# A change to a kernel

A Trainium2 kernel in raw Bass. Each change is traced through the code before it is run; then its result is given, and at the end why.

## The inputs

From the reference program:

~~~python
kernel_name = 'mk_flamingo_gated_d1_seqx_r4_f5d648'
~~~

The reference program's inputs, by name, type and shape:

~~~text
x: float32 [4, 512, 256]
ctx_2048: float32 [4, 512, 512]
g_xattn: float32 [1]
g_ffn: float32 [1]
L0_xattn_w_qkv: float32 [768, 256]
L0_xattn_w_proj: float32 [256, 256]
L0_xattn_b_proj: float32 [256]
L0_ffn_router_w: float32 [256, 8]
L0_ffn_w1: float32 [8, 256, 1024]
L0_ffn_w2: float32 [8, 1024, 256]
L0_ffn_bias: float32 [1, 1, 256]
~~~

## The kernel

This version passes the check below. Parts that the changes do not touch are left out, as marked.

~~~python
from contextlib import ExitStack
import concourse.bass as bass
from concourse import mybir
ALU = mybir.AluOpType
ACT = mybir.ActivationFunctionType
F32 = mybir.dt.float32
F32R = mybir.dt.float32r
BF16 = mybir.dt.bfloat16
U32 = mybir.dt.uint32
I32 = mybir.dt.int32
AX_X = mybir.AxisListType.X
P = 128
B, T, C = 4, 512, 256
H, D = 16, 16
TC = 512
NKEY = TC + T
KT = NKEY // P
QT = T // P
G, HG = 4, 4
NGROUP = B * G
E, F, TOPK = 8, 1024, 2
EW = 32
NTOK = B * T
CAP = NTOK // E
SLOTS = TOPK * CAP
NSLOT = E * SLOTS
ROW = C + TOPK + 1
NPART = 3
PAIRS = [(0, 0), (0, 1), (0, 2), (1, 0), (1, 1), (2, 0)]
KROWS = len(PAIRS) * D
AROWS = KROWS + NPART
EPS = 1e-5
ROOT_SEED = 1597463007.0
NEWTON = 3
NORM_LINKS = 7 + 3 * NEWTON
NOBODY = 1 << 20
DROPPED = 1 << 16
SLOTS_PER_GROUP = 16
STEPS = NGROUP * SLOTS_PER_GROUP
PERIOD = G * SLOTS_PER_GROUP
LEAD = 24
TURN = PERIOD - LEAD
UNITS_AFTER = {B - 2: (2, 2, 2, 2, 2), B - 1: (2, 2, 2, 4, 4)}
NP = 4
# ... lines 45 to 69 left out
ROUTE_AT = {7: ["attn_t0"], 8: ["attn_t1"], 10: ["proj0"], 11: ["stats0"], 12: ["proj1"],
# ... lines 71 to 74 left out
LAST_EARLY = {STEPS - 23: "last_t0", STEPS - 19: "last_proj0", STEPS + 2: "last_proj_2", STEPS + 6: "last_proj_3"}
LAST_ROUTE_AT = {7: ["last_t1"], 8: ["last_proj1", "variance"] + ["newton"] * NEWTON + ["norm0", "norm1"],
                 9: ["last_x1_t"], 10: ["router", "router_t", "softmax", "top2", "expert_of", "ranks", "scatter"]}
SHARED = ("last_t0", "last_t1", "turn_out", "turn_max", "attn_t0", "attn_t1", "proj0", "proj1", "x1_t0", "x1_t1", "router", "router_t",
          "ranks")
TURNS = 2 * G + 9
class Tally:
    def __init__(self):
        self.n, self.reg, self.per = 0, None, 0
    def step(self, m=1):
        self.n += m
    def at(self, d=0):
        return self.n + d if self.reg is None else self.reg * self.per + (self.n + d)
    def begin(self, reg, per):
        self.reg, self.per, self.n0 = reg, per, self.n
    def end(self, turns):
        assert self.n - self.n0 == self.per, (self.n - self.n0, self.per)
        self.n, self.reg = self.n0 + self.per * turns, None
def build(nc, x_in, ctx_kT, ctx_v, g_x, g_f, w_qkvT, w_projT, b_proj, router_w, w1, w2, bias, out):
    stack = ExitStack()
    phase1 = ExitStack()
    phase2 = ExitStack()
    def sb(name, shape, dt, where=stack):
        return where.enter_context(nc.sbuf_tensor(name, shape, dt))
    def sem(name):
        return stack.enter_context(nc.semaphore(name))
    with stack:
# ... lines 102 to 108 left out
        tanh_g = sb("tanh_g", [P, 2], F32)
        b_row = sb("b_row", [P, C], F32)
        bias_row = sb("bias_row", [P, C], F32)
        x_sb = sb("x_sb", [P, B * QT, C], F32)
# ... lines 113 to 115 left out
        meanvar = sb("meanvar", [P, B * QT, 2], F32)
        rstd = sb("rstd", [P, B * QT], F32)
        var = sb("var", [P, B * QT], F32)
        held_p = sb("held_p", [P, 10], F32)
        held = sb("held", [P, 2], F32)
# ... lines 121 to 127 left out
        o_natT = sb("o_natT", [P, 2, T], F32, phase1)
        w_p = sb("w_p", [P, 2, C], F32, phase1)
        w_r = sb("w_r", [P, 2, EW], F32, phase1)
        lgT = sb("logits_T", [P, P], F32, phase1)
        xd = sb("xd", [P, QT, ROW], F32, phase1)
        x1T = sb("x1T", [P, 2, T], F32, phase1)
        rden = sb("rden", [P, QT, HG], F32, phase1)
        mx = sb("mx", [P, 2, SLOTS_PER_GROUP], F32, phase1)
        neg_m = sb("neg_m", [SLOTS_PER_GROUP, P], F32, phase1)
        neg_parts = sb("neg_parts", [SLOTS_PER_GROUP, NPART, P], BF16, phase1)
        lmax = sb("lmax", [P, QT], F32, phase1)
        lshift = sb("lshift", [P, QT, E], F32, phase1)
        lexp = sb("lexp", [P, QT, E], F32, phase1)
# ... lines 141 to 146 left out
        hot_sum = sb("hot_sum", [P, TOPK * E], F32, phase1)
        carry = sb("carry", [P, TOPK * E], BF16, phase1)
        pos = sb("pos", [P, QT, TOPK * E], F32, phase1)
        over = sb("over", [P, QT, TOPK * E], F32, phase1)
        slot_f = sb("slot_f", [P, QT, TOPK], F32, phase1)
        slot_u = sb("slot_u", [P, QT, TOPK], U32, phase1)
        parts = sb("parts", [P, NPART, 4, T], BF16, phase1)
        c_parts = sb("c_parts", [P, NPART, 2, T], BF16, phase1)
        empty = sb("empty", [P, ROW], F32, phase1)
        with ExitStack() as early:
            xn = sb("xn", [P, QT, C], F32, early)
            xnT = sb("xnT", [P, 2, T], F32, early)
            w_qkv = sb("w_qkv", [P, 2, 3 * C], F32, early)
            qk = sb("qk", [P, 4, T], F32, early)
            ctxk = sb("ctxk", [P, 2, T], F32, early)
        pexp = [sb(f"pexp{i}", [P, HG, T], F32, phase1) for i in range(NP)]
        phase1.close()
        w1_p = [[sb(f"w1_{h}0", [P, 2, F], F32R, phase2) for h in ("hi", "lo")]]
        w2_p = [[sb(f"w2_{h}0", [P, F // P, C], F32R, phase2) for h in ("hi", "lo")]]
        w1_raw.append(sb("w1_raw1", [P, 2, F], F32, phase2))
        w2_raw.append(sb("w2_raw1", [P, F // P, C], F32, phase2))
# ... lines 168 to 176 left out
        ps = stack.enter_context(nc.psum_tensor("ps", [P, 8, 512], F32))
        q_dram = nc.dram_tensor("q_parts", (B, NPART, C, T), BF16, kind="Internal").ap()
        k_dram = nc.dram_tensor("k_parts", (B, NPART, C, NKEY), BF16, kind="Internal").ap()
        slot_dram = nc.dram_tensor("slot_rows", (NSLOT, ROW), F32, kind="Internal").ap()
        chain_v, chain_p = sem("chain_v"), sem("chain_p")
# ... lines 182 to 189 left out
        parts_done, cparts_done = [sem("q_parts_done"), sem("k_parts_done")], sem("cparts_done")
        parts_out, cparts_out = [sem("q_parts_stored"), sem("k_parts_stored")], sem("cparts_stored")
        xb_done = sem("xb_done")
# ... lines 193 to 196 left out
        st_ready, exp_done = sem("scores_ready"), sem("exp_done")
        pv_done, o_copied = sem("pv_done"), sem("o_copied")
        v_set = sem("v_set")
        misc_ready, misc_free = sem("misc_ready"), sem("misc_free")
        shift_done = sem("shift_parts_done")
        x1_done, xd_done = sem("x1_done"), sem("xd_done")
        last_ready, x1T_done = sem("last_ready"), sem("x1T_done")
        lexp_done, hot_done, slot_done = sem("lexp_done"), sem("hot_done"), sem("slot_done")
        res_done, res_out, scattered = sem("residual_done"), sem("residual_stored"), sem("scattered")
        w_raw_in = [sem(f"w_raw_in{i}") for i in range(2)]
        xe_in = [sem(f"xe_in{i}") for i in range(2)]
        xeT_ready, xeT_done = sem("xeT_ready"), sem("xeT_done")
        w_hi, w1_lo, w2_lo = sem("w_hi"), sem("w1_lo"), sem("w2_lo")
# ... lines 210 to 212 left out
        xd_free = sem("xd_free")
        def bank(i, n=1):
            return ps[:, i, :] if n == 1 else ps[:, i:i + n, :]
        def pieces(x):
            flat = x[:, :, :].rearrange("p a b -> p (a b)")
            return [flat[:, 0:F], flat[:, F:2 * F]]
        def scores_bank(c, j):
            return bank(j if c > STEPS - LEAD and c % 2 else 4 + j)
        MISC = bank(7)
        SPE = SLOTS // P
        FT = F // P
        def run_steps(eng, steps, tallies, turn=TURN):
            steps(0, turn)
            with eng.Fori(0, B - 1) as i:
                for t, per in tallies:
                    t.begin(i, per)
                steps(turn, turn + PERIOD, i)
                for t, per in tallies:
                    t.end(B - 1)
            steps(turn + PERIOD * (B - 1), STEPS + PERIOD)
# ... lines 233 to 236 left out
            def load_ctxk(b):
                sp.wait_ge(cparts_done, b + 1)
                sp.dma_start(ctxk[:, :, :], ctx_kT[b].rearrange("(m p) t -> p m t", p=P)).then_inc(ctxk_in, 16)
            def store_ctx(b):
                sp.wait_ge(cparts_done, b + 2)
                for i in range(NPART):
                    sp.dma_start(k_dram[b, i, :, 0:TC].rearrange("(m p) t -> p m t", p=P),
                                 c_parts[:, i, :, :]).then_inc(cparts_out, 16)
                if b + 1 < B:
                    load_ctxk(b + 1)
            def store_qk(b):
                for half, dram in enumerate((q_dram[b], k_dram[b, :, :, TC:NKEY])):
                    sp.wait_ge(parts_done[half], b + 2)
                    for i in range(NPART):
                        sp.dma_start(dram[i].rearrange("(m p) t -> p m t", p=P),
                                     parts[:, i, 2 * half:2 * half + 2, :]).then_inc(parts_out[half], 16)
            def wait_stored(b):
                sp.wait_ge(cparts_out, 3 * 16 * (b + 2))
                for half in range(2):
                    sp.wait_ge(parts_out[half], 3 * 16 * (b + 2))
            def fill_slots(piece):
                n = NSLOT // P // 4
                sp.wait_ge(empty_done, 1)
                sp.dma_start(slot_dram.rearrange("(n p) c -> p n c", p=P)[:, piece * n:(piece + 1) * n, :],
                             empty[:, :].rearrange("p (o c) -> p o c", o=1).to_broadcast([P, n, ROW])) \
                    .then_inc(empty_out, 16)
            def shift_rows(g):
                sp.wait_ge(shift_done, shifts.at())
                for i in range(NPART):
                    sp.dma_start(q6[KROWS + i:KROWS + i + 1, HG * g:HG * (g + 1), :]
                                 .rearrange("o h (q t) -> o (h q) t", t=P),
                                 neg_parts[:, i, :]).then_inc(shift_in[g], 16)
            def load_weights(e, k):
                sp.dma_start(w1_raw[k][:, :, :], w1[bass.ds(e, 1)].rearrange("a (k p) f -> p (a k) f", p=P)) \
                    .then_inc(w_raw_in[k], 16)
                sp.dma_start(w2_raw[k][:, :, :], w2[bass.ds(e, 1)].rearrange("a (k p) c -> p (a k) c", p=P)) \
                    .then_inc(w_raw_in[k], 16)
            def load_rows(e, k):
                sp.dma_start(xe[k][:, :, :], slot_dram[bass.ds(e * SLOTS, SLOTS), :]
                             .rearrange("(s p) c -> p s c", p=P)).then_inc(xe_in[k], 16)
            def load_group(b, g):
                for r, (pq, pk) in enumerate(PAIRS):
                    sp.dma_start(q6[r * D:(r + 1) * D, HG * g:HG * (g + 1), :],
                                 q_dram[bass.ds(b, 1), pq, HG * D * g:HG * D * (g + 1), :]
                                 .rearrange("a (h d) t -> d (a h) t", d=D)).then_inc(qk_in[g], 16)
                    sp.dma_start(k6[r * D:(r + 1) * D, HG * g:HG * (g + 1), :],
                                 k_dram[bass.ds(b, 1), pk, HG * D * g:HG * D * (g + 1), :]
                                 .rearrange("a (h d) t -> d (a h) t", d=D)).then_inc(qk_in[g], 16)
# ... lines 285 to 323 left out
            def steps(c0, c1, i=0):
                for c in range(c0, c1):
                    for what, n in steps_at(c):
                        if what == "scores":
                            st.step(2)
                        elif what == "load":
                            sp.wait_ge(st_ready, st.at(-4))
                            load_group(i + n // G, n % G)
                        elif what == "turn_max":
                            shifts.step()
                            shift_rows(n % G)
# ... lines 335 to 341 left out
            def reload(n, k):
                sp.wait_ge(w1_lo, n * 2 + 2)
                sp.wait_ge(w2_lo, n * 2 + 2)
                load_weights(n + 2, k)
                sp.wait_ge(y_done, (n + 1) * SPE + 2)
                load_rows(n + 2, k)
# ... lines 348 to 352 left out
        def _(pool):
            link_n = Tally()
            def link(ins):
                ins.then_inc(chain_p, 1)
                link_n.step()
                pool.wait_ge(chain_p, link_n.at())
            def touch(k):
                return pool.tensor_tensor(held_p[:, k:k + 1], held_p[:, 9:10], held_p[:, 9:10], ALU.mult)
            def hold(k):
                touch(k).then_inc(chain_p, 1)
                link_n.step()
            def copy(dst, src):
                names = {2: "p (a) -> p a", 3: "p (a b) -> p a b", 4: "p (a b c) -> p a b c"}[len(src.shape)]
                units = {k: 1 for k in "abc"[:len(src.shape) - 2]}
                one = held_p[0:src.shape[0], 9:10].rearrange(names, **units)
                return pool.tensor_tensor(dst, src, one.to_broadcast(list(src.shape)), ALU.mult)
            def spread(row, n):
                return row[:, :].rearrange("p (o c) -> p o c", o=1).to_broadcast([P, n, C])
# ... lines 371 to 391 left out
            def batch(b):
                pool.wait_ge(ctxk_in, (b + 1) * 16)
                pool.wait_ge(cparts_out, (b + 1) * (3 * 16))
                link(copy(c_parts[:, 0], ctxk[:, :, :]))
                link(pool.tensor_tensor(ctxk[:, :, :], ctxk[:, :, :], c_parts[:, 0], ALU.subtract))
                link(copy(c_parts[:, 1], ctxk[:, :, :]))
                pool.tensor_tensor(c_parts[:, 2], ctxk[:, :, :], c_parts[:, 1], ALU.subtract) \
                    .then_inc(cparts_done, 1)
            pv, turn, rt = Tally(), Tally(), Tally()
            def set_v(b, g):
                for half in range(2):
                    ins = copy(
                        v_ones[:, half * QT:(half + 1) * QT, HG * g:HG * (g + 1), 0:D],
                        v_stash[:, half, bass.ds(b, 1), :, HG * D * g:HG * D * (g + 1)]
                        .rearrange("p o t (h d) -> p (o t) h d", d=D))
                ins.then_inc(v_set, 1)
            def cut_max():
                pool.wait_ge(misc_free, turn.at())
                link(copy(neg_parts[:, 0, :], neg_m[:, :]))
                link(pool.tensor_tensor(neg_m[:, :], neg_m[:, :], neg_parts[:, 0, :], ALU.subtract))
                link(copy(neg_parts[:, 1, :], neg_m[:, :]))
                pool.tensor_tensor(neg_parts[:, 2, :], neg_m[:, :], neg_parts[:, 1, :], ALU.subtract) \
                    .then_inc(shift_done, 1)
            def last_part(b):
                pool.wait_ge(middle_done, b + 1)
                pool.tensor_tensor(parts[:, 2, 0:2, :], qk[:, 0:2, :], parts[:, 1, 0:2, :], ALU.subtract) \
                    .then_inc(parts_done[0], 1)
# ... lines 419 to 437 left out
            pool.wait_ge(xn_done, B)
            pool.tensor_tensor(x_sb[:, :, :], x_sb[:, :, :], spread(b_row, B * QT), ALU.add).then_inc(xb_done, 1)
            def cut_w1(n, k):
                for j, (lo, raw, hi) in enumerate(zip(pieces(w1_p[k][1]), pieces(w1_raw[k]), pieces(w1_p[k][0]))):
                    pool.wait_ge(w_hi, n * 4 + (j + 1))
                    pool.tensor_tensor(lo, raw, hi, ALU.subtract).then_inc(w1_lo, 1)
            def steps(c0, c1, i=0):
                for c in range(c0, c1):
                    for what, n in steps_at(c):
                        if what in SHARED:
                            turn.step()
                        if what == "norm1" and c >= STEPS:
                            cut_w1(0, 0)
                        if what == "values":
                            pv.step()
                        elif what == "set_v":
                            pool.wait_ge(pv_done, pv.at(-1 - 2 * KT))
                            set_v(i + n // G, n % G)
                        elif what == "turn_max":
                            pool.wait_ge(shift_in[(n - 1) % G], (i + ((n - 1) // G + 1)) * (16 * NPART))
                            cut_max()
                        elif what == "scatter":
                            rt.step()
                            pool.wait_ge(empty_out, 4 * 16)
                            pool.wait_ge(slot_done, rt.at())
                            hold(0)
                            for t in range(QT):
                                for k in range(TOPK):
                                    pool.indirect_dma_start(
                                        out=slot_dram, out_offset=bass.IndirectOffsetOnAxis(
                                            ap=slot_u[:, t, k:k + 1], axis=0),
                                        in_=xd[:, t, :], in_offset=None,
                                        bounds_check=NSLOT - 1, oob_is_err=False).then_inc(scattered, 16)
                            pool.wait_ge(xd_done, rt.at())
                            rows = x_sb[:, bass.ds(i * QT + n * QT, QT), :]
                            pool.tensor_tensor(rows, rows, spread(bias_row, QT), ALU.add).then_inc(res_done, 1)
                            pool.wait_ge(res_done, rt.at())
                            hold(1)
                            pool.dma_start(out[bass.ds(i * T + n * T, T), :].rearrange("(q p) c -> p q c", p=P),
                                           rows).then_inc(res_out, 16)
                            pool.wait_ge(scattered, rt.at() * (QT * TOPK * 16))
                            touch(2).then_inc(xd_free, 1)
            run_steps(pool, steps, [(pv, G * KT), (turn, TURNS), (rt, 1), (link_n, 3 * G + 2)])
            def add_rows(n, k):
                pool.wait_ge(tok_done, n + 1)
                link(touch(8))
                for s in range(SPE):
                    pool.wait_ge(y_done, n * SPE + (s + 3))
                    hold(3 + s)
                    pool.indirect_dma_start(
                        out=out, out_offset=bass.IndirectOffsetOnAxis(ap=tok_u[k][:, s:s + 1], axis=0),
                        in_=y_sb[k][:, s, :], in_offset=None, bounds_check=NTOK - 1, oob_is_err=False,
                        compute_op=ALU.add).then_inc(added, 16)
                pool.wait_ge(added, n * (SPE * 16) + SPE * 16)
                touch(7).then_inc(rows_added, 1)
# ... lines 493 to 503 left out
        @block.scalar
        def _(act):
            act.sem_inc(qkv_out, 6)
            act.sem_inc(h_out, 4)
            act.wait_ge(gate_in, 32)
            act.activation(tanh_g[:, :], gates[:, :], ACT.Tanh).then_inc(gates_done, 1)
            st, kt_n, turn, oc, rt, tmax = (Tally() for _ in range(6))
            def evict(dst, scale=1.0, src=MISC):
                turn.step()
                act.wait_ge(misc_ready, turn.at())
                return act.activation(dst, src, ACT.Copy, scale=scale).then_inc(misc_free, 1)
            def cut_high(n, k):
                act.wait_ge(w_raw_in[k], (n - k) * 16 + 32)
                for raw, part in ((w1_raw, w1_p), (w2_raw, w2_p)):
                    for hi, src in zip(pieces(part[k][0]), pieces(raw[k])):
                        act.activation(hi, src, ACT.Copy).then_inc(w_hi, 1)
            def turn_max():
                tmax.step()
                evict(neg_m[:, :], -1.0, MISC[0:SLOTS_PER_GROUP, 0:P])
            def project(b, last=False):
                for k in range(2):
                    act.wait_ge(xnT_ready, b * 2 + (k + 1))
                    act.activation(xnT[:, k, :], bank(6 + k), ACT.Copy).then_inc(xnT_done, 1)
                for j in range(2):
                    act.wait_ge(qkv_ready, b * 6 + (j + 1))
                    act.activation(v_stash[:, 1, bass.ds(b, 1), 2 * j:2 * j + 2, :].rearrange("p o t c -> p (o t c)"),
                                   bank(6 + j), ACT.Copy).then_inc(qkv_out, 1)
                for m in range(4):
                    if m % 2 == 0:
# ... lines 533 to 536 left out
                    act.activation(qk[:, m, :], bank(4 + m % 2), ACT.Copy, scale=scale)
                    act.activation(parts[:, 0, m, :], bank(4 + m % 2), ACT.Copy, scale=scale).then_inc(qkv_out, 1)
                    if m == 2:
                        act.wait_ge(high_done, b + 1)
                        act.activation(parts[:, 1, 0:2, :], qk[:, 0:2, :], ACT.Copy).then_inc(middle_done, 1)
                        if last:
                            turn_max()
# ... lines 544 to 546 left out
            def steps(c0, c1, i=0):
                for c in range(c0, c1):
                    for what, n in steps_at(c):
                        if what == "scores":
                            kt, pair = c % SLOTS_PER_GROUP // 2, c % 2
                            buf = pexp[kt % NP]
                            if pair == 0:
                                kt_n.step()
                                if c >= 2 * NP:
                                    act.wait_ge(pv_done, kt_n.at(-NP))
                            for j in range(2):
                                st.step()
                                act.wait_ge(st_ready, st.at())
                                act.activation(buf[:, 2 * pair + j, :], scores_bank(c, j), ACT.Exp).then_inc(exp_done, 1)
                        elif what == "copy_out":
                            oc.step()
                            act.wait_ge(pv_done, oc.at() * KT)
                            act.wait_ge(misc_ready, turn.at())
                            act.activation(o_t[:, :], bank(6), ACT.Copy).then_inc(o_copied, 1)
                        elif what == "turn_max":
                            act.wait_ge(shift_done, tmax.at())
                            turn_max()
                        elif what in ("attn_t0", "attn_t1"):
                            evict(o_natT[:, int(what[-1]), :])
                        elif what in ("last_t0", "last_t1"):
                            evict(o_natT[:, int(what[-1]), :])
                        elif what in ("x1_t0", "x1_t1"):
                            evict(x1T[:, int(what[-1]), :])
                        elif what == "router":
                            evict(lgT[:, :], src=MISC[:, 0:P])
                        elif what == "last_x1_t":
                            act.wait_ge(last_ready, 3)
                            act.activation(x1T[:, 0, :], bank(4), ACT.Copy).then_inc(x1T_done, 1)
                        elif what in SHARED:
                            turn.step()
                        elif what == "softmax":
                            rt.step()
                            act.wait_ge(misc_free, turn.at())
                            act.activation(lexp[:, :, :], lshift[:, :, :], ACT.Exp).then_inc(lexp_done, 1)
                        if what == "last_t1":
                            cut_high(0, 0)
            for half in range(2):
                act.wait_ge(parts_done[half], B + 1)
            act.wait_ge(cparts_done, B + 1)
            run_steps(act, steps, [(st, 2 * PERIOD), (kt_n, G * KT), (turn, TURNS), (oc, G), (rt, 1), (tmax, G)])
            def hidden(n):
                for f in range(FT):
                    act.wait_ge(h_ready, n * FT + (f + 1))
                    act.wait_ge(hid_done, n * FT + (f + 1))
                    act.activation(hid[:, f % 4, :], bank(2 + f % 4), ACT.Gelu_apprx_tanh).then_inc(h_out, 1)
                    act.wait_ge(h_out, n * FT + (f + 5))
                    act.activation(hid_p[0][:, f, :], hid[:, f % 4, :], ACT.Copy).then_inc(hhi_done, 1)
            hidden(0)
            with act.Fori(0, (E - 2) // 2) as j:
# ... lines 601 to 607 left out
        def _(dve):
            link_n = Tally()
            def link(ins):
                ins.then_inc(chain_v, 1)
                link_n.step()
                dve.wait_ge(chain_v, link_n.at())
            def hold():
                dve.tensor_copy(held[:, 0:1], held[:, 1:2]).then_inc(chain_v, 1)
                link_n.step()
            def x_row(b, t):
                return x_sb[:, bass.ds(b * QT + t, 1), :].rearrange("p o c -> p (o c)")
            def moments(slots, row):
                for t in slots:
                    ins = dve.bn_stats(stats[:, t, :], row(t))
                return ins
            def variance(slots):
                hold()
                for t in slots:
                    ins = dve.bn_aggr(meanvar[:, t, :], stats[:, t, :])
                link(ins)
                at = slice(slots[0], slots[-1] + 1)
                link(dve.tensor_scalar(var[:, at], meanvar[:, at, 1], EPS, None, ALU.add))
                link(dve.tensor_scalar(rstd[:, at].bitcast(I32), var[:, at].bitcast(I32), -0.5, ROOT_SEED,
                                       ALU.mult, ALU.add))
            def newton(slots):
                at = slice(slots[0], slots[-1] + 1)
                link(dve.scalar_tensor_tensor(out=root_t[:, at], in0=rstd[:, at], scalar=-0.5, in1=rstd[:, at],
                                              op0=ALU.mult, op1=ALU.mult))
                link(dve.tensor_tensor(root_t[:, at], root_t[:, at], var[:, at], ALU.mult))
                link(dve.scalar_tensor_tensor(out=rstd[:, at], in0=root_t[:, at], scalar=1.5, in1=rstd[:, at],
                                              op0=ALU.add, op1=ALU.mult))
            def normalise(dst, b, tiles, slot=0):
                for t in tiles:
                    ins = dve.tensor_scalar(dst[:, t, 0:C], x_row(b, t), meanvar[:, slot + t, 0:1],
                                            rstd[:, slot + t:slot + t + 1], ALU.subtract, ALU.mult)
                return ins
            def norms_of(slots):
                link(moments(slots, lambda t: x_sb[:, t, :]))
                variance(slots)
                for _ in range(NEWTON):
                    newton(slots)
            def cut_q(b):
                dve.wait_ge(qkv_out, b * 6 + 10)
                dve.tensor_tensor(qk[:, 0:2, :], qk[:, 0:2, :], parts[:, 0, 0:2, :], ALU.subtract) \
                    .then_inc(high_done, 1)
            def cut_k(b):
                dve.wait_ge(qkv_out, b * 6 + 12)
                x = qk[:, 2:4, :]
                link(dve.tensor_tensor(x, x, parts[:, 0, 2:4, :], ALU.subtract))
                link(dve.tensor_copy(parts[:, 1, 2:4, :], x))
                dve.tensor_tensor(parts[:, 2, 2:4, :], x, parts[:, 1, 2:4, :], ALU.subtract) \
                    .then_inc(parts_done[1], 1)
            unit, turn, rt = Tally(), Tally(), Tally()
            def row_max(u):
                unit.step()
                dve.wait_ge(s_ready, unit.at())
                group, j = u // SLOTS_PER_GROUP, u % SLOTS_PER_GROUP
                dve.reduce_max(mx[:, group % 2, j:j + 1], bank(2 * (u % 2), 2).rearrange("p a t -> p (a t)"),
                               AX_X).then_inc(max_done, 1)
            def normalise_next(b):
                for t in range(QT):
                    slot = b * QT + t
                    ins = dve.tensor_scalar(xn[:, t, :], x_row(b, t), at_slot(meanvar[:, :, 0], slot),
                                            at_slot(rstd, slot), ALU.subtract, ALU.mult)
                ins.then_inc(xn_done, 1)
            def at_slot(x, slot):
                return x[:, bass.ds(slot, 1)]
            def next_batch(b):
                dve.wait_ge(xnT_ready, (b + 1) * 2)
                normalise_next(b + 1)
# ... lines 678 to 705 left out
            def wait_turn():
                turn.step()
                dve.wait_ge(misc_ready, turn.at())
            def per_row(x, n, shape):
                return x.rearrange("p (q o) -> p q o", o=1).to_broadcast(shape)
            def steps(c0, c1, i=0):
                for c in range(c0, c1):
                    for what, n in steps_at(c):
                        if what == "max":
                            row_max(n)
                        elif what == "turn_out":
# ... lines 717 to 719 left out
                            g = n % G
                            dve.tensor_tensor(
                                o_nat[:, :, HG * D * g:HG * D * (g + 1)].rearrange("p q (h d) -> p q h d", d=D),
                                o4[:, :, :, 0:D],
                                rden[:, :, :].rearrange("p q (h o) -> p q h o", o=1).to_broadcast([P, QT, HG, D]),
                                ALU.mult).then_inc(misc_free, 1)
                        elif what in ("proj0", "proj1"):
                            wait_turn()
                            j = int(what[-1])
                            rows = x_sb[:, bass.ds((i + n) * QT + 2 * j, 2), :].rearrange("p o c -> p (o c)")
                            dve.wait_ge(xb_done, 1)
                            dve.scalar_tensor_tensor(out=rows, in0=MISC, scalar=tanh_g[:, 0:1], in1=rows,
                                                     op0=ALU.mult, op1=ALU.add).then_inc(misc_free, 1)
                        elif what == "last_proj1":
                            for j in range(2):
                                rows = x_sb[:, n * QT + 2 * j:n * QT + 2 * j + 2, :]
                                dve.wait_ge(last_ready, j + 1)
                                link(dve.scalar_tensor_tensor(out=rows, in0=bank(2 - 2 * j, 2)[:, :, 0:C], scalar=tanh_g[:, 0:1], in1=rows,
                                                              op0=ALU.mult, op1=ALU.add))
# ... lines 739 to 741 left out
                        elif what == "last_x1_t":
                            dve.wait_ge(last_ready, 4)
                            dve.tensor_copy(x1T[:, 1, :], bank(5)).then_inc(x1T_done, 1)
                            cut_w2(0, 0, 0)
                            cut_w2(0, 0, 1)
                        elif what in ("stats0", "stats1"):
                            dve.wait_ge(misc_free, turn.at())
                            hold()
                            half = int(what[-1])
                            ins = moments(range(2 * half, 2 * half + 2), lambda t: x_row(i + n, t))
                            if half:
                                link(ins)
                        elif what == "variance":
                            variance(range(QT))
                        elif what == "newton":
                            newton(range(QT))
                        elif what == "norm0":
                            rt.step()
                            dve.wait_ge(xd_free, rt.at())
                            normalise(xd, i + n, (0, 1))
                        elif what == "norm1":
                            normalise(xd, i + n, (2, 3)).then_inc(x1_done, 1)
                        elif what == "router_t":
                            wait_turn()
                            lg = MISC[:, 0:P].rearrange("p (q e) -> p q e", e=EW)[:, :, 0:E]
                            link(dve.tensor_reduce(lmax[:, :], lg, AX_X, ALU.max))
                            dve.tensor_tensor(lshift[:, :, :], lg, per_row(lmax[:, :], E, [P, QT, E]),
                                              ALU.subtract).then_inc(misc_free, 1)
                        elif what == "top2":
                            dve.wait_ge(lexp_done, rt.at())
                            link(dve.tensor_reduce(lsum[:, :], lexp[:, :, :], AX_X, ALU.add))
                            link(dve.reciprocal(lsum[:, :], lsum[:, :]))
# ... lines 774 to 794 left out
                        elif what == "ranks":
# ... lines 796 to 800 left out
                            dve.tensor_scalar(over[:, :, :], rk, float(CAP), float(DROPPED), ALU.is_ge, ALU.mult) \
                                .then_inc(misc_free, 1)
                            link(dve.tensor_reduce(hot_sum[:, :], hot[:, :, :].rearrange("p q n -> p n q"),
                                                   AX_X, ALU.add))
                            dve.wait_ge(misc_free, turn.at())
                            dve.tensor_tensor(carry[:, :], carry[:, :], hot_sum[:, :], ALU.add)
                            link(dve.tensor_tensor(pos[:, :, :], pos[:, :, :], over[:, :, :], ALU.add))
# ... lines 808 to 812 left out
                            turn.step()
            def cut_w2(n, k, j):
                dve.wait_ge(w_hi, n * 4 + (j + 3))
                dve.tensor_tensor(pieces(w2_p[k][1])[j], pieces(w2_raw[k])[j], pieces(w2_p[k][0])[j],
                                  ALU.subtract).then_inc(w2_lo, 1)
            turn.step()
            run_steps(dve, steps, [(unit, PERIOD), (turn, TURNS), (rt, 1),
                                   (link_n, G + NORM_LINKS + 1 + 8 + 4)])
            def cut_rows(n, k):
                for c in range(2):
                    dve.wait_ge(xeT_ready, n * 2 + (c + 1))
                    link(dve.tensor_copy(xeT[0][:, c, :], bank(c)))
                    dve.tensor_tensor(xeT[1][:, c, :], bank(c), xeT[0][:, c, :], ALU.subtract).then_inc(xeT_done, 1)
                dve.wait_ge(rows_added, n + 1)
                dve.tensor_copy(tok_u[k][:, :], xe[k][:, :, ROW - 1]).then_inc(tok_done, 1)
            def results(n, k):
                for s in range(SPE):
                    dve.wait_ge(y_ready, n * SPE + (s + 1))
                    w = C + s * P // CAP
                    dve.tensor_scalar(y_sb[k][:, s, :], bank(6 + s % 2)[:, 0:C], xe[k][:, s, w:w + 1], None,
                                      ALU.mult).then_inc(y_done, 1)
            def hidden(n, k, first=False):
                for f in range(FT):
                    dve.wait_ge(hhi_done, n * FT + (f + 1))
                    dve.tensor_tensor(hid_p[1][:, f, :], hid[:, f % 4, :], hid_p[0][:, f, :], ALU.subtract) \
                        .then_inc(hid_done, 1)
                    if f in (1, 3) and not first:
                        cut_w2(n, k, f // 2)
            cut_rows(0, 0)
            hidden(0, 0, first=True)
            def expert(n, k):
                cut_rows(n, k)
                results(n - 1, 1 - k)
                hidden(n, k)
# ... lines 847 to 854 left out
        def _(pe):
# ... lines 856 to 858 left out
            def max_scores(u, i=0):
                g, j = u // SLOTS_PER_GROUP, u % SLOTS_PER_GROUP
                head, qt = g % G * HG + j // QT, j % QT
                if j == 0:
                    pe.wait_ge(qk_in[g % G], (i + (g // G + 1)) * (2 * 16 * len(PAIRS)))
                if u >= 2:
                    pe.wait_ge(max_done, unit.at(-1))
                for half in range(2):
                    mm = pe.matmul(bank(2 * (u % 2) + half), q6[0:KROWS, head, qt * P:(qt + 1) * P],
                                   k6[0:KROWS, head, half * 512:(half + 1) * 512], start=True, stop=True)
                mm.then_inc(s_ready, 1)
                unit.step()
            def take_turn(u=None):
                if u is None:
                    pe.wait_ge(misc_free, turn.at())
                turn.step()
            def turn_max(g, first=False):
                pe.wait_ge(max_done, group_units(g))
                take_turn(0 if first else None)
                pe.transpose(MISC[0:SLOTS_PER_GROUP, 0:P], mx[:, g % 2, :], ident[:, :]).then_inc(misc_ready, 1)
            tm = Tally()
            def group_units(g):
                tm.step()
                return tm.at() * SLOTS_PER_GROUP
            def project(b, counts=()):
                def units(point):
                    if counts:
                        for _ in range(counts[point]):
                            max_scores(unit.n)
# ... lines 888 to 917 left out
            def steps(c0, c1, i=0):
                for c in range(c0, c1):
                    s = c % SLOTS_PER_GROUP
                    for what, n in steps_at(c):
# ... lines 922 to 990 left out
                        elif what in ("last_proj0", "last_proj_2", "last_proj_3", "last_proj1"):
                            if what in ("last_proj0", "last_proj1"):
                                pe.wait_ge(misc_free, turn.at())
                                pe.wait_ge(consts_in, 4 * 16)
                            else:
                                pe.wait_ge(exp_done, 2 * STEPS)
                            half = int(what == "last_proj1")
                            tiles = {"last_proj0": (0, 1), "last_proj1": range(QT)}.get(what, (int(what[-1]),))
                            for t in tiles:
                                mm = pe.matmul(bank((2 + t) % QT)[:, 0:C], o_natT[:, half, t * P:(t + 1) * P],
                                               w_p[:, half, :], start=(half == 0), stop=(half == 1))
                                if half and t % 2:
                                    mm.then_inc(last_ready, 1)
                        elif what == "last_x1_t":
                            pe.wait_ge(x1_done, rt.at())
                            for k in range(2):
                                for q in range(QT):
                                    mm = pe.transpose(bank(4 + k)[:, q * P:(q + 1) * P], xd[:, q, k * P:(k + 1) * P],
                                                      ident[:, :])
                                mm.then_inc(last_ready, 1)
                        elif what == "router":
# ... lines 1012 to 1019 left out
                        elif what == "router_t":
                            take_turn()
                            pe.transpose(MISC[:, 0:P], lgT[:, :], ident[:, :]).then_inc(misc_ready, 1)
                        elif what == "ranks":
                            take_turn()
# ... lines 1025 to 1033 left out
            def to_out(c):
                return -1 if c < STEPS else 0
            run_steps(pe, steps, [(unit, PERIOD), (st, 2 * PERIOD), (pv, G * KT), (turn, TURNS), (group, G),
                                  (rt, 1), (tm, G)])
            def rows(n, k):
                pe.wait_ge(xe_in[k], (n - k) * 8 + 16)
                for c in range(2):
                    for s in range(SPE):
                        mm = pe.transpose(bank(c)[:, s * P:(s + 1) * P], xe[k][:, s, c * P:(c + 1) * P], ident[:, :])
                    mm.then_inc(xeT_ready, 1)
            PASSES = [(0, 0), (0, 1), (1, 0)]
            def hidden(n, k):
                pe.wait_ge(w1_lo, n * 2 + 2)
                for f in range(FT):
                    pe.wait_ge(h_out, n * FT + (f + 1))
                    terms = [(c, a, b) for c in range(2) for a, b in PASSES]
                    for c, a, b in terms:
                        if f == 0 and (a, b) == PASSES[0]:
                            pe.wait_ge(xeT_done, n * 2 + (c + 1))
                        mm = pe.matmul(bank(2 + f % 4), w1_p[k][a][:, c, f * P:(f + 1) * P], xeT[b][:, c, :],
                                       start=(c, a, b) == terms[0], stop=(c, a, b) == terms[-1])
                    mm.then_inc(h_ready, 1)
            def results(n, k):
                pe.wait_ge(w2_lo, n * 2 + 2)
                for s in range(SPE):
                    pe.wait_ge(y_done, n * SPE + (s + 1))
                    terms = [(f, a, b) for f in range(FT) for a, b in PASSES]
                    for f, a, b in terms:
                        if s == 0 and (a, b) == PASSES[0]:
                            pe.wait_ge(hid_done, n * FT + (f + 5))
                        mm = pe.matmul(bank(6 + s % 2)[:, 0:C], hid_p[a][:, f, s * P:(s + 1) * P], w2_p[k][b][:, f, :],
                                       start=(f, a, b) == terms[0], stop=(f, a, b) == terms[-1])
                    mm.then_inc(y_ready, 1)
# ... lines 1067 to 1079 left out
_OUT = ((B, T, C), "float32")
def kernel(**inputs):
# ... lines 1082 to 1102 left out
    args = [nc.dram_tensor(k, v.shape, mybir.dt.from_np(v.dtype), kind="ExternalInput").ap()
            for k, v in arrays.items()]
    args.append(nc.dram_tensor("out", (NTOK, C), F32, kind="ExternalOutput").ap())
# ... lines 1106 to 1109 left out
~~~

## The check

Each version is built for the chip and then run in the instruction-level simulator with its race detector on. The run must end, and the outputs must be finite and agree with the reference within bounds. A version can fail by a data race, a semaphore race, a deadlock, NaN or inf, wrong values, a read of memory that it has not written, or a refusal by the build. The simulator fills memory that was never written with NaN and refuses most reads of bytes that still belong to an earlier tile. The race detector takes semaphore waits and drains, with what follows from them, as order. Queue order serves between TensorE's matmuls and transposes, except in the row-tile case below; on another engine it does not order a compute instruction's write after an earlier compute instruction's read, whatever the distance. It also counts as data races, when nothing orders them, two engines on one PSUM bank and 32-partition quadrant, reads included; two matmuls from different row tiles of one tiling mode into one bank and quadrant; and two Pool instructions in which different Q7 cores both read or both write the same 16 partitions, the cores being counted from each operand's start partition. A wait on an engine's compute instruction covers its earlier compute instructions. Most reads of SBUF or PSUM bytes last written under another tensor's name are refused, padding included.

## Change 1, to the kernel above

~~~diff
--- before.py
+++ after.py
@@ -131,6 +131,7 @@
         lgT = sb("logits_T", [P, P], F32, phase1)
         xd = sb("xd", [P, QT, ROW], F32, phase1)
         x1T = sb("x1T", [P, 2, T], F32, phase1)
+        shift = sb("shift", [P, QT], F32, phase1)
         rden = sb("rden", [P, QT, HG], F32, phase1)
         mx = sb("mx", [P, 2, SLOTS_PER_GROUP], F32, phase1)
         neg_m = sb("neg_m", [SLOTS_PER_GROUP, P], F32, phase1)
@@ -150,6 +151,8 @@
         over = sb("over", [P, QT, TOPK * E], F32, phase1)
         slot_f = sb("slot_f", [P, QT, TOPK], F32, phase1)
         slot_u = sb("slot_u", [P, QT, TOPK], U32, phase1)
+        with ExitStack() as early:
+            prj = sb("prj", [P, 2, T], F32, early)
         parts = sb("parts", [P, NPART, 4, T], BF16, phase1)
         c_parts = sb("c_parts", [P, NPART, 2, T], BF16, phase1)
         empty = sb("empty", [P, ROW], F32, phase1)
@@ -157,8 +160,10 @@
             xn = sb("xn", [P, QT, C], F32, early)
             xnT = sb("xnT", [P, 2, T], F32, early)
             w_qkv = sb("w_qkv", [P, 2, 3 * C], F32, early)
+            sb("to_third", [P, HG * T - 6 * C], F32, early)
+            ctxk = sb("ctxk", [P, 2, T], F32, early)
+            sb("to_fourth", [P, 2, T], F32, early)
             qk = sb("qk", [P, 4, T], F32, early)
-            ctxk = sb("ctxk", [P, 2, T], F32, early)
         pexp = [sb(f"pexp{i}", [P, HG, T], F32, phase1) for i in range(NP)]
         phase1.close()
         w1_p = [[sb(f"w1_{h}0", [P, 2, F], F32R, phase2) for h in ("hi", "lo")]]
@@ -200,6 +205,7 @@
         misc_ready, misc_free = sem("misc_ready"), sem("misc_free")
         shift_done = sem("shift_parts_done")
         x1_done, xd_done = sem("x1_done"), sem("xd_done")
+        root_done, x1_added = sem("root_done"), sem("x1_added")
         last_ready, x1T_done = sem("last_ready"), sem("x1T_done")
         lexp_done, hot_done, slot_done = sem("lexp_done"), sem("hot_done"), sem("slot_done")
         res_done, res_out, scattered = sem("residual_done"), sem("residual_stored"), sem("scattered")
@@ -448,6 +454,13 @@
                             turn.step()
                         if what == "norm1" and c >= STEPS:
                             cut_w1(0, 0)
+                        if what in ("proj0", "proj1"):
+                            half = int(what[-1])
+                            rows = x_sb[:, bass.ds((i + n) * QT + 2 * half, 2), :].rearrange("p o c -> p (o c)")
+                            pool.wait_ge(xb_done, 1)
+                            pool.wait_ge(misc_free, turn.at())
+                            hold(3 + half)
+                            pool.tensor_tensor(rows, rows, prj[:, half, :], ALU.add).then_inc(x1_added, 1)
                         if what == "values":
                             pv.step()
                         elif what == "set_v":
@@ -477,7 +490,7 @@
                                            rows).then_inc(res_out, 16)
                             pool.wait_ge(scattered, rt.at() * (QT * TOPK * 16))
                             touch(2).then_inc(xd_free, 1)
-            run_steps(pool, steps, [(pv, G * KT), (turn, TURNS), (rt, 1), (link_n, 3 * G + 2)])
+            run_steps(pool, steps, [(pv, G * KT), (turn, TURNS), (rt, 1), (link_n, 3 * G + 4)])
             def add_rows(n, k):
                 pool.wait_ge(tok_done, n + 1)
                 link(touch(8))
@@ -507,11 +520,11 @@
             act.sem_inc(h_out, 4)
             act.wait_ge(gate_in, 32)
             act.activation(tanh_g[:, :], gates[:, :], ACT.Tanh).then_inc(gates_done, 1)
-            st, kt_n, turn, oc, rt, tmax = (Tally() for _ in range(6))
+            st, kt_n, turn, oc, rt, tmax, nt = (Tally() for _ in range(7))
             def evict(dst, scale=1.0, src=MISC):
                 turn.step()
                 act.wait_ge(misc_ready, turn.at())
-                return act.activation(dst, src, ACT.Copy, scale=scale).then_inc(misc_free, 1)
+                return act.activation(dst, src, ACT.Identity, scale=scale).then_inc(misc_free, 1)
             def cut_high(n, k):
                 act.wait_ge(w_raw_in[k], (n - k) * 16 + 32)
                 for raw, part in ((w1_raw, w1_p), (w2_raw, w2_p)):
@@ -552,6 +565,11 @@
                             buf = pexp[kt % NP]
                             if pair == 0:
                                 kt_n.step()
+                                if c == 4:
+                                    act.wait_ge(cparts_done, B + 1)
+                                if c == 6:
+                                    act.wait_ge(parts_done[0], B + 1)
+                                    act.wait_ge(parts_done[1], B + 1)
                                 if c >= 2 * NP:
                                     act.wait_ge(pv_done, kt_n.at(-NP))
                             for j in range(2):
@@ -572,6 +590,21 @@
                             evict(o_natT[:, int(what[-1]), :])
                         elif what in ("x1_t0", "x1_t1"):
                             evict(x1T[:, int(what[-1]), :])
+                        elif what in ("proj0", "proj1"):
+                            evict(prj[:, int(what[-1]), :], scale=tanh_g[:, 0:1])
+                        elif what in ("norm0", "norm1"):
+                            if what == "norm0":
+                                nt.step()
+                                act.wait_ge(root_done, nt.at())
+                                act.wait_ge(xd_free, nt.at())
+                            if what == "norm0" or c < STEPS:
+                                for t in ((0, 1) if what == "norm0" else (2, 3)):
+                                    ins = act.activation(
+                                        xd[:, t, 0:C],
+                                        x_sb[:, bass.ds((i + n) * QT + t, 1), :].rearrange("p o c -> p (o c)"),
+                                        ACT.Identity, bias=shift[:, t:t + 1], scale=rstd[:, t:t + 1])
+                                if what == "norm1" or c >= STEPS:
+                                    ins.then_inc(x1_done, 1)
                         elif what == "router":
                             evict(lgT[:, :], src=MISC[:, 0:P])
                         elif what == "last_x1_t":
@@ -585,10 +618,8 @@
                             act.activation(lexp[:, :, :], lshift[:, :, :], ACT.Exp).then_inc(lexp_done, 1)
                         if what == "last_t1":
                             cut_high(0, 0)
-            for half in range(2):
-                act.wait_ge(parts_done[half], B + 1)
-            act.wait_ge(cparts_done, B + 1)
-            run_steps(act, steps, [(st, 2 * PERIOD), (kt_n, G * KT), (turn, TURNS), (oc, G), (rt, 1), (tmax, G)])
+            run_steps(act, steps, [(st, 2 * PERIOD), (kt_n, G * KT), (turn, TURNS), (oc, G), (rt, 1), (tmax, G),
+                                   (nt, 1)])
             def hidden(n):
                 for f in range(FT):
                     act.wait_ge(h_ready, n * FT + (f + 1))
@@ -657,7 +688,7 @@
                 link(dve.tensor_copy(parts[:, 1, 2:4, :], x))
                 dve.tensor_tensor(parts[:, 2, 2:4, :], x, parts[:, 1, 2:4, :], ALU.subtract) \
                     .then_inc(parts_done[1], 1)
-            unit, turn, rt = Tally(), Tally(), Tally()
+            unit, turn, rt, xa = (Tally() for _ in range(4))
             def row_max(u):
                 unit.step()
                 dve.wait_ge(s_ready, unit.at())
@@ -723,13 +754,6 @@
                                 o4[:, :, :, 0:D],
                                 rden[:, :, :].rearrange("p q (h o) -> p q h o", o=1).to_broadcast([P, QT, HG, D]),
                                 ALU.mult).then_inc(misc_free, 1)
-                        elif what in ("proj0", "proj1"):
-                            wait_turn()
-                            j = int(what[-1])
-                            rows = x_sb[:, bass.ds((i + n) * QT + 2 * j, 2), :].rearrange("p o c -> p (o c)")
-                            dve.wait_ge(xb_done, 1)
-                            dve.scalar_tensor_tensor(out=rows, in0=MISC, scalar=tanh_g[:, 0:1], in1=rows,
-                                                     op0=ALU.mult, op1=ALU.add).then_inc(misc_free, 1)
                         elif what == "last_proj1":
                             for j in range(2):
                                 rows = x_sb[:, n * QT + 2 * j:n * QT + 2 * j + 2, :]
@@ -745,7 +769,8 @@
                             cut_w2(0, 0, 0)
                             cut_w2(0, 0, 1)
                         elif what in ("stats0", "stats1"):
-                            dve.wait_ge(misc_free, turn.at())
+                            xa.step()
+                            dve.wait_ge(x1_added, xa.at())
                             hold()
                             half = int(what[-1])
                             ins = moments(range(2 * half, 2 * half + 2), lambda t: x_row(i + n, t))
@@ -757,10 +782,13 @@
                             newton(range(QT))
                         elif what == "norm0":
                             rt.step()
+                            dve.scalar_tensor_tensor(out=shift[:, :], in0=meanvar[:, 0:QT, 0], scalar=-1.0,
+                                                     in1=rstd[:, 0:QT], op0=ALU.mult, op1=ALU.mult) \
+                                .then_inc(root_done, 1)
+                        elif what == "norm1" and c >= STEPS:
                             dve.wait_ge(xd_free, rt.at())
-                            normalise(xd, i + n, (0, 1))
-                        elif what == "norm1":
-                            normalise(xd, i + n, (2, 3)).then_inc(x1_done, 1)
+                            hold()
+                            normalise(xd, n, (2, 3)).then_inc(x1_done, 1)
                         elif what == "router_t":
                             wait_turn()
                             lg = MISC[:, 0:P].rearrange("p (q e) -> p q e", e=EW)[:, :, 0:E]
@@ -816,7 +844,7 @@
                 dve.tensor_tensor(pieces(w2_p[k][1])[j], pieces(w2_raw[k])[j], pieces(w2_p[k][0])[j],
                                   ALU.subtract).then_inc(w2_lo, 1)
             turn.step()
-            run_steps(dve, steps, [(unit, PERIOD), (turn, TURNS), (rt, 1),
+            run_steps(dve, steps, [(unit, PERIOD), (turn, TURNS), (rt, 1), (xa, 2),
                                    (link_n, G + NORM_LINKS + 1 + 8 + 4)])
             def cut_rows(n, k):
                 for c in range(2):
@@ -1002,7 +1030,7 @@
                                 if half and t % 2:
                                     mm.then_inc(last_ready, 1)
                         elif what == "last_x1_t":
-                            pe.wait_ge(x1_done, rt.at())
+                            pe.wait_ge(x1_done, rt.at(1))
                             for k in range(2):
                                 for q in range(QT):
                                     mm = pe.transpose(bank(4 + k)[:, q * P:(q + 1) * P], xd[:, q, k * P:(k + 1) * P],
~~~

### Trace

1. The hunks, in order.
   - `shift` [P,QT] F32 is added in phase1, 16 bytes.
   - `prj` [P,2,T] F32 is allocated in a stack that closes before `parts`.
   - The early buffers are reordered, with pads, under `pexp0..3`.
   - Semaphores `root_done` and `x1_added` are new.
   - Pool adds `prj` to `x_sb` at proj0/proj1, and its link total becomes 3*G+4.
   - ACT: `evict` uses Identity. The pre-loop waits move to c==4 and c==6. ACT now evicts proj and does the norm tiles. Tally `nt` is new.
   - DVE: the proj branch goes, the stats branches wait `x1_added`, norm0 computes `shift`, and norm1 remains only for c >= STEPS. Tally `xa` is new.
   - PE waits `rt.at(1)` in `last_x1_t`.

2. Layout under pexp, where each pexp is 4*512*4 = 8192 bytes. `xn` 4096 + `xnT` 4096 = pexp0. `w_qkv` 6144 + `to_third` (2048-1536)*4 = 2048 fills pexp1. `ctxk` 4096 + `to_fourth` 4096 = pexp2. `qk` 8192 = pexp3. The early total is 32768, equal to the four pexp, so the extent grows only by `shift` and its rounding.

3. Do the exps of c=0..3 overwrite live bytes, now that nothing is awaited before the loop? They write pexp0 and pexp1, which are `xn`, `xnT` and `w_qkv`. PE is the consumer of these, and `st_ready` for c=0 is incremented by a later PE instruction. A wait on it covers PE's earlier ones, and PE had waited for ACT's `xnT_done` and for the DVE rows. Closed by `act.wait_ge(st_ready, st.at())`.

4. c=4: kt=2, pair=0, so `cparts_done >= B+1` = 5 is awaited before pexp2. The last toucher of `ctxk` is Pool's subtract, which carries that increment. c=6: kt=3, and both `parts_done` are awaited at 5. Half 0 comes from Pool's `last_part`, which waited ACT's `middle_done`; half 1 comes from DVE's `cut_k`. All users of `qk` lie before them. c=8 falls under the `pv_done` wait as before.

5. `prj` aliases bytes 0..4095 of `parts`, which is exactly `parts[:, 0, 0:4, :]`. Its first write is batch 0's proj0, past c=64. By then ACT has waited `parts_done` 5/5 at c=6, so the compute readers are finished. The SP stores of `parts` must also have landed. `wait_stored` waits `parts_out`, but its calls are in the omitted lines; the chain from there would be qk_in, PE, misc_ready, ACT. The printed lines show no break. No printed line touches `parts` after the loop starts, so each read of `prj` sees bytes written under that name.

6. Turn counts. ACT: proj was counted by the SHARED branch, and now `evict` does `turn.step()` in an earlier elif, one step either way. DVE: with its branch gone, proj must reach the trailing branch whose visible body is `turn.step()`. attn_t0 has no printed DVE branch either and must be counted there for TURNS = 2*4+9 = 17 to pass the assert, so the missing `wait_turn` is replaced. Pool steps at the top for SHARED, so `wait_ge(misc_free, turn.at())` asks for the count including ACT's proj eviction, the same form `cut_max` uses for `neg_m`. PE's next take waits that same count.

7. Links. Pool gains two holds per period: 12+4 = 16 matches two proj events. DVE's new `hold()` runs only when c >= STEPS = 256; the loop traces c=40..103, so the loop total is unchanged. `xa` steps at stats0 and stats1, per 2. `nt` steps once.

8. Does Pool's add meet anything unordered in `x_sb`? First trip i=0: Pool waits `xb_done` 1 (its own earlier add), then ACT's eviction, adds rows 0,1 and sets `x1_added`=1; proj1 gives 2. DVE waits 1 and 2 in stats0/stats1. On the trip i=2 the values are 5 and 6. ACT's `prj` rewrite in the next batch follows Pool's read through x1_added, DVE stats, root_done and ACT's wait. Operands are SBUF only, legal for GpSimd.

9. The DVE waits removed outright were `misc_ready`, `xb_done` and `misc_free`; `xd_free` is kept only at norm1 of the last batch. `last_proj1` still reads batch 3 rows that Pool wrote in the `xb_done` add. DVE has by then waited `x1_added` 6, a later Pool instruction, which covers it. The former `misc_free` wait before stats protected proj's own write, and that write is now Pool's.

10. `tanh_g` is now an ACT scale, written by ACT at the start with no direct self-wait. PE waited ACT's later `xnT_done`, and ACT waits PE's `misc_ready`, so the write is complete. An ACTIVATE accepts a per-partition scale, and the move from Copy to Identity keeps scale*x. The Trainium skill (ScalarE: Activation LUTs) lists identity among the filler functions in every set.

11. Norm: `shift = (mean * -1) * rstd`, so ACT gives rstd*x - mean*rstd, the same value up to rounding. The inputs come from linked instructions. `root_done` sits on the shift write and covers `rstd`. In the next batch DVE overwrites `rstd` and `shift` only after x1_done, PE, misc_ready and router_t, hence after ACT's reads.

12. `xd` now has two writers. ACT waits `xd_free` at nt = 1, 2, 3, 4, the same counts DVE used. DVE's weight columns and Pool's scatter come after router_t, hence after PE's wait on x1_done; the bias add on `x_sb` is behind the same chain, so ACT's reads are finished.

13. `x1_done` count: batches 0..2 give one each on norm1 (1, 2, 3). The last batch gives one from ACT at norm0 (tiles 0,1) and one from DVE at norm1 (tiles 2,3), total 5. The earlier version supplied 4 and waited `rt.at()`, so `rt.at(1)` is 5. Can the fifth be met with one writer missing? No, 3+1 is only 4. Can a steady wait of 3 be met by a last-batch increment? Those follow batch 2's chain. DVE's tiles also wait `xd_free` 4.

14. A cycle? ACT at norm0 waits for DVE, DVE for Pool's add, Pool for ACT's proj eviction, which is earlier in ACT's order, and that for PE. All engines walk `steps_at` in one order; every new wait points backwards. `xd_free` comes from the previous scatter.

15. Does the move by `shift` and its rounding disturb phase2 aliases? Buffers before `shift` (`o_natT`, `w_p`, `xd`, `x1T`) stay; later ones slide slightly. The phase2 map is partly omitted, so exact edges cannot be formed.

16. No fault stands in the printed lines. The riskiest access is ACT's write of `prj` over `parts`; the compute side is closed by `act.wait_ge(parts_done[0], B + 1)` and its partner, the store side depends on `wait_stored` in omitted lines. Second is the last batch's split `xd`, closed by `pe.wait_ge(x1_done, rt.at(1))`. The forecast is a pass, with the remaining risk in a race over aliased bytes.

Verdict before the run: it passes the check (chance of passing: 83 in 100).

### Result

The version failed with a data race.

~~~text
RaceCondition: Single-core race (core 0)
WRITE(held) without proper synchronization with prior op WRITE(held) which is DVE instruction #201, but this WRITE is only synchronized with DVE instructions through #200.
Prior Instruction I-2984 : DVE TensorCopy wait:S[x1_added]>=R[DVE_tmp_2981] out=[dt.float32@held_set:[[2, 128], [1, 1]]] in=[dt.float32@held_set+1:[[2, 128], [1, 1]]]  update:S[chain_v]++1
Current Instruction I-3014 : DVE TensorCopy wait:S[x1_added]>=R[DVE_tmp_3011] out=[dt.float32@held_set:[[2, 128], [1, 1]]] in=[dt.float32@held_set+1:[[2, 128], [1, 1]]]  update:S[chain_v]++1
~~~

## Trying a fix

Prior I-2984 is DVE #201 and current I-3014 a later one; both are `hold()` copies into `held[:, 0:1]` behind a wait on `x1_added`. Only `stats0` and `stats1` hold behind that wait, and sync reaches DVE #200 alone. `stats0` holds but never links, because `link(ins)` runs only for `half` 1. Formerly DVE's own proj1 instruction stood between the two (likely, by `ROUTE_AT`) and incremented `misc_free`; the wait on it before the `stats1` hold covered the `stats0` hold. The change moved that write to Pool, whose `x1_added` says nothing of DVE's hold. The repair must order the second hold after the first: `chain_v` is already incremented by the hold, so waiting for `link_n.at()` there suffices. The holds in `variance` and `norm1` follow links; Pool's new holds use columns 3 and 4.

~~~diff
--- before.py
+++ after.py
@@ -772,4 +772,5 @@
                             xa.step()
                             dve.wait_ge(x1_added, xa.at())
+                            dve.wait_ge(chain_v, link_n.at())
                             hold()
                             half = int(what[-1])
~~~

Before `stats1` holds, `link_n.at()` includes the increment of the `stats0` hold, so its write is complete. At `stats0` the wait repeats what the last link gave. Every counted increment is from an earlier DVE instruction, so no cycle arises, and no tally total or byte moves. What remains is a second fault hidden by the first: the aliasing of `prj` with `parts`, the moved phase2 edges, or the split `xd` of the last batch. Chance of passing: 80 in 100.

The patched version passed the check.

The run confirms that a wait on `chain_v` before the second `hold()` closes the race; the patched version was not run on a chip. The patch cures the fault with real order. It gives up no part of the change, only the freedom of the second `hold()` to start before the first completes. The printed line of `ROUTE_AT` puts `stats0` at 11 and `proj1` at 12; only the place of `stats1` is in left-out lines, and that it comes after `proj1` is inferred from the rows it reads. No other printed place needs the same repair.

## Why change 1 failed

The rule that decides the case comes from the statement of the check and from its message: queue position on DVE does not order two writes of the same bytes, and a wait or an explicit drain must cover the earlier one. Before the change the protection was `dve.wait_ge(misc_free, turn.at())`, a wait of DVE on its own later increment, which covers DVE's earlier instructions.

On a chip nothing printed is harmed: both copies write the same value from `held[:, 1:2]`, and no printed line reads column 0.

The trace in hindsight. Step 9 went wrong. It says "The former `misc_free` wait before stats protected proj's own write, and that write is now Pool's." It assumed that the wait had one purpose, and never asked what orders the two writes that `hold()` makes right after it.

On DVE, step 7 counted only the new `hold()` in `norm1` and left the existing ones unvisited. A list of the unlinked writes in the stats branch would have shown the gap, since `if half:` leaves the first hold without a link. Pool's add behind `x1_added` waits only on `xb_done`, which Pool itself sets, and on `misc_free`, which likely no DVE instruction increments any more between the two holds.

Step 16 then said "No fault stands in the printed lines", which is false, since the `hold()` call and the `if half:` are printed. It ranked the `prj` alias and the split `xd` as the main risks, and the patched version passed with both left as they were. The counts in steps 7 and 13 hold up on recounting: 16 chain increments on Pool per period, and an `x1_done` total of 5.

To carry over. When work moves off an engine and a wait on its own increment becomes a wait on another engine's, list the earlier reads and writes on that engine that the old wait covered, dummy holds included. For each one whose bytes a later instruction touches in conflict, check that the new semaphore's chain or another wait still covers it.
